# A change to a kernel

A Trainium2 kernel in Tile for eight cores. Each change is traced through the code before it is run; then its result is given, and at the end why.

## The inputs

From the reference program:

~~~python
kernel_name = 'mk_conv_preact_d2_conv_nchw512_2547f3'
~~~

The reference program's inputs, by name, type and shape, before any split over the cores:

~~~text
x: bfloat16 [4, 512, 64, 64]
L0_conv_norm_g: bfloat16 [512]
L0_conv_norm_b: bfloat16 [512]
L0_conv_in_proj_w: bfloat16 [512, 128]
L0_conv_conv_w: bfloat16 [256, 4]
L0_conv_conv_b: bfloat16 [256]
L0_conv_x_proj_w: bfloat16 [40, 256]
L0_conv_dt_proj_w: bfloat16 [256, 8]
L0_conv_dt_proj_b: bfloat16 [256]
L0_conv_A_log: bfloat16 [256, 16]
L0_conv_D_param: bfloat16 [256]
L0_conv_out_proj_w: bfloat16 [128, 256]
L0_conv_proj_w: bfloat16 [512, 512]
L0_conv_proj_b: bfloat16 [512]
L0_conv_skip_scale: bfloat16 [1]
L1_conv_w_qkv: bfloat16 [1536, 512]
L1_conv_b_qkv: bfloat16 [1536]
L1_conv_w_out: bfloat16 [512, 512]
L1_conv_b_out: bfloat16 [512]
~~~

## The kernel

This version passes the check below.

~~~python
import concourse.bass as bass
from concourse import mybir
F32 = mybir.dt.float32
BF = mybir.dt.bfloat16
A = mybir.AluOpType
AF = mybir.ActivationFunctionType
AX = mybir.AxisListType
GROUPS = [list(range(8))]
NB, L, BLK, NBLK, CH, NCH, CT, NS = 4, 4096, 1024, 4, 2048, 2, 256, 16
TT = BLK // 128
EXPSET = "natural_log_exp_and_others"
def input_shard_spec():
    return {}
def kernel(tc, ins, outs):
    with tc.manual_schedule(engines={mybir.EngineType.Activation}):
        _kernel(tc, ins, outs)
def _kernel(tc, ins, outs):
    nc = tc.nc
    from contextlib import ExitStack
    with ExitStack() as es:
        wp = es.enter_context(tc.tile_pool(name="wp", bufs=1))
        sp = es.enter_context(tc.tile_pool(name="sp", bufs=1))
        pp = es.enter_context(tc.psum_pool(name="pp", bufs=1))
        _body(tc, nc, ins, outs[0], wp, sp, pp)
def _body(tc, nc, ins, out, wp, sp, pp):
    v, s, g, t, sy = nc.vector, nc.scalar, nc.gpsimd, nc.tensor, nc.sync
    xv = ins["x"][:, :, :, :].rearrange("b c h w -> b c (h w)")
    ov = out[:, :, :, :].rearrange("b c h w -> b c (h w)")
    pid = sy.partition_id()
    hoff = (pid & 1) * 128
    ooff = 128 - hoff
    def W(shape, name, dt=BF):
        return wp.tile(shape, dt, name=name)
    def S(shape, name, bufs=1, dt=BF, tag=None):
        return sp.tile(shape, dt, name=name, tag=tag or name, bufs=bufs)
    def M():
        return pp.tile([128, 512], F32, name="m", tag="m", bufs=2)
    def MB():
        return pp.tile([128, 8, 128], BF, name="m", tag="m", bufs=2)
    def tok_load(b):
        xt = S([128, 4, NCH, CT], "xt", 2)
        for k in range(NCH):
            src = xv[b].rearrange("(ck p) l -> p ck l", p=128)
            sy.dma_start(out=xt[:, :, k, :], in_=src[:, :, bass.ds(pid * CT + k * CH, CT)])
        return xt
    xts = {0: tok_load(0)}
    def load(shape, name, src, dt=BF):
        tl = W(shape, name, dt)
        sy.dma_start(out=tl[:], in_=src)
        return tl
    inw = [
        load([128, 128], "inw0", ins["L0_conv_in_proj_w"][bass.ds(hoff, 128), :]),
        load([128, 128], "inw1", ins["L0_conv_in_proj_w"][bass.ds(ooff, 128), :]),
        load([128, 128], "inwz", ins["L0_conv_in_proj_w"][bass.ds(hoff + 256, 128), :]),
    ]
    offs = [hoff, ooff]
    cw = [load([128, 4], f"cw{i}", ins["L0_conv_conv_w"][bass.ds(o, 128), :]) for i, o in enumerate(offs)]
    def col(name, key, off):
        return load([128, 1], name, ins[key][bass.ds(off, 128)].unsqueeze(1))
    cb = [col(f"cb{i}", "L0_conv_conv_b", o) for i, o in enumerate(offs)]
    xp = [load([40, 128], f"xp{i}", ins["L0_conv_x_proj_w"][:, bass.ds(o, 128)]) for i, o in enumerate(offs)]
    dtw = load([128, 8], "dtw", ins["L0_conv_dt_proj_w"][bass.ds(hoff, 128), :])
    dtb = col("dtb", "L0_conv_dt_proj_b", hoff)
    alog = load([128, 16], "alog", ins["L0_conv_A_log"][bass.ds(hoff, 128), :])
    dpar = col("dpar", "L0_conv_D_param", hoff)
    def ch4(name, key):
        return load([128, 4], name, ins[key][:].rearrange("(k p) -> p k", p=128))
    ng = ch4("ng", "L0_conv_norm_g")
    nb = ch4("nb", "L0_conv_norm_b")
    pb = ch4("pb", "L0_conv_proj_b")
    bo = ch4("bo", "L1_conv_b_out")
    bv = load([128, 4], "bv", ins["L1_conv_b_qkv"][1024:1536].rearrange("(k p) -> p k", p=128))
    skb = load([128, 1], "skb", ins["L0_conv_skip_scale"][:].unsqueeze(0).broadcast_to([128, 1]))
    bqk = W([128, 1024], "bqk")
    g.memset(bqk[:], 0.0)
    sy.dma_start(out=bqk[0:1, :], in_=ins["L1_conv_b_qkv"][0:1024].unsqueeze(0))
    opw = load([128, 256], "opw", ins["L0_conv_out_proj_w"][:, :])
    def load_rows(key):
        src = ins[key][:, :].rearrange("(k p) c -> p k c", p=128)
        tl = S([128, src.shape[1], 512], "stg", tag="jc")
        sy.dma_start(out=tl[:], in_=src)
        return tl
    s.preload_act_table_set(EXPSET)
    idn = W([128, 128], "idn")
    g.memset(idn[:], 1.0)
    g.affine_select(idn[:], idn[:], pattern=[[-1, 128]], compare_op=A.is_equal, fill=0.0, base=0, channel_multiplier=1)
    ones = W([128, 128], "ones")
    g.memset(ones[:], 1.0 / 512)
    e0 = W([128, 128], "e0")
    g.memset(e0[:], 0.0)
    g.memset(e0[0:1, :], 1.0)
    gm = W([128, 128], "gm", F32)
    g.memset(gm[:], 1.0 / 128)
    gmv = gm[:].rearrange("p (a b) -> p a b", b=16)
    g.affine_select(gmv, gmv, pattern=[[-16, 8], [0, 16]], compare_op=A.is_ge, fill=0.0, base=0, channel_multiplier=1)
    g.affine_select(gmv, gmv, pattern=[[16, 8], [0, 16]], compare_op=A.is_ge, fill=0.0, base=15, channel_multiplier=-1)
    eps5 = W([128, 1], "eps5", F32)
    g.memset(eps5[:], 1e-5)
    one1 = W([128, 1], "one1", F32)
    g.memset(one1[:], 1.0)
    mt = W([128, 4, 128], "mt")
    g.memset(mt[:], 0.0)
    def f32col(name, src, n=1):
        tl = W([128, n], name, F32)
        v.tensor_copy(tl[:], src[:])
        return tl
    cwf = [f32col(f"cwf{i}", cw[i], 4) for i in range(2)]
    cbf = [f32col(f"cbf{i}", cb[i]) for i in range(2)]
    dtbf = f32col("dtbf", dtb)
    ngf, nbf = f32col("ngf", ng, 4), f32col("nbf", nb, 4)
    bof, bvf = f32col("bof", bo, 4), f32col("bvf", bv, 4)
    an = W([128, 16], "an", F32)
    s.activation(an[:], alog[:], AF.Exp)
    v.tensor_scalar(an[:], an[:], -1.0, None, A.mult)
    ddiag = W([128, 128], "ddiag")
    v.tensor_scalar(ddiag[:], idn[:], dpar[:, 0:1], None, A.mult)
    sdiag = W([128, 128], "sdiag")
    v.tensor_scalar(sdiag[:], idn[:], skb[:, 0:1], None, A.mult)
    wx, wc, xpt = [], [], []
    for hf in range(2):
        ws = S([128, 4, 128], f"ws{hf}", tag="ja" if hf else "jb")
        for j in range(4):
            v.tensor_scalar(ws[:, j, :], inw[hf][:], cwf[hf][:, j : j + 1], None, A.mult)
        ps = MB()
        for j in range(4):
            t.transpose(ps[:, j, :], ws[:, j, :], idn[:])
        tl = W([128, 4, 128], f"wx{hf}")
        v.tensor_copy(tl[:], ps[:, 0:4, :])
        wx.append(tl)
    ps = MB()
    t.transpose(ps[:, 0, :], inw[2][:], idn[:])
    for hf in range(2):
        t.transpose(ps[:, 1 + hf, 0:40], xp[hf][:], idn[0:40, 0:40])
    t.transpose(ps[0:8, 3, :], dtw[:], idn[:])
    wz = W([128, 128], "wz")
    v.tensor_copy(wz[:], ps[:, 0, :])
    for hf in range(2):
        tl = W([128, 32], f"xpt{hf}")
        v.tensor_copy(tl[:], ps[:, 1 + hf, 8:40])
        xpt.append(tl)
    dtwt = W([8, 128], "dtwt")
    v.tensor_copy(dtwt[:], ps[0:8, 3, :])
    ps = M()
    for hf in range(2):
        t.matmul(ps[:, hf * 128 : hf * 128 + 128], xp[hf][0:8, :], dtwt[:], start=True, stop=True)
    for hf in range(2):
        tl = W([128, 128], f"wc{hf}")
        v.tensor_copy(tl[:], ps[:, hf * 128 : hf * 128 + 128])
        wc.append(tl)
    opt = W([128, 2, 128], "opt")
    prt = W([128, 4, 512], "prt")
    qkt = W([128, 4, 1536], "qkt")
    wot = W([128, 4, 512], "wot")
    pbias = W([128, 4], "pbias", F32)
    def weights_job():
        ps = MB()
        for h in range(2):
            t.transpose(ps[:, h, :], opw[:, h * 128 : h * 128 + 128], idn[:])
        v.tensor_copy(opt[:], ps[:, 0:2, :])
        yield
        raw = S([128, 4, 512], "prraw", tag="ja")
        prw = load_rows("L0_conv_proj_w")
        for o2 in range(2):
            ps = MB()
            for o in range(2):
                for ck in range(4):
                    t.transpose(ps[:, o * 4 + ck, :], prw[:, o2 * 2 + o, ck * 128 : ck * 128 + 128], idn[:])
            for o in range(2):
                ot = o2 * 2 + o
                v.tensor_copy(raw[:, :, ot * 128 : ot * 128 + 128], ps[:, o * 4 : o * 4 + 4, :])
            yield
        psb = M()
        for ot in range(4):
            for ck in range(4):
                t.matmul(psb[:, ot : ot + 1], raw[:, ck, ot * 128 : ot * 128 + 128], nb[:, ck : ck + 1], start=ck == 0, stop=ck == 3)
        v.tensor_tensor(pbias[:], psb[:, 0:4], pb[:], A.add)
        yield
        gt = S([128, 4, 512], "prg", tag="jb")
        for ck in range(4):
            v.tensor_scalar(gt[:, ck, :], raw[:, ck, :], ngf[:, ck : ck + 1], None, A.mult)
        psw = M()
        for ck in range(4):
            t.matmul(psw[:], ones[:], gt[:, ck, :], start=ck == 0, stop=ck == 3)
        for ck in range(4):
            v.tensor_tensor(prt[:, ck, :], gt[:, ck, :], psw[:], A.subtract)
        yield
        qkw = load_rows("L1_conv_w_qkv")
        for o2 in range(6):
            ps = MB()
            for o in range(2):
                for ck in range(4):
                    t.transpose(ps[:, o * 4 + ck, :], qkw[:, o2 * 2 + o, ck * 128 : ck * 128 + 128], idn[:])
            for o in range(2):
                ot = o2 * 2 + o
                v.tensor_copy(qkt[:, :, ot * 128 : ot * 128 + 128], ps[:, o * 4 : o * 4 + 4, :])
            yield
        wow = load_rows("L1_conv_w_out")
        wo2 = S([128, 4, 512], "wo2", tag="ja")
        for o in range(4):
            g.tensor_copy(wo2[:, o, :].rearrange("q (h d) -> q h d", h=8), wow[:, o, :].rearrange("q (d h) -> q h d", h=8))
        for o2 in range(2):
            ps = MB()
            for o in range(2):
                for p in range(4):
                    t.transpose(ps[:, o * 4 + p, :], wo2[:, o2 * 2 + o, p * 128 : p * 128 + 128], idn[:])
            for o in range(2):
                ot = o2 * 2 + o
                v.tensor_copy(wot[:, :, ot * 128 : ot * 128 + 128], ps[:, o * 4 : o * 4 + 4, :])
            yield
    def gather(dst, src, pattern):
        with tc.collective(replica_groups=GROUPS, shared_outs=[dst], sems=1) as cc:
            inc = cc.remote_dma_broadcast_einops(dst, src, remote_sem=cc.sems[0], repeat=pattern)
            cc.wait_inc(cc.sems[0], inc, acquire=[dst])
    def alltoall(pairs, full):
        with tc.collective(replica_groups=GROUPS, shared_outs=[full], sems=1) as cc:
            inc = 0
            for dst, src in pairs:
                inc += cc.remote_dma_broadcast_einops(dst, src, remote_sem=cc.sems[0], rearrange="R p S i -> S p R i")
            cc.wait_inc(cc.sems[0], inc, acquire=[full])
    def group_stats(xt3, nm):
        st6 = S([128, 4, 6], "st6", 2, F32)
        for ck in range(4):
            v.bn_stats(st6[:, ck, :], xt3[:, ck, :])
        mv = S([128, 4, 2], "mv", 2, F32)
        for ck in range(4):
            v.bn_aggr(mv[:, ck, :], st6[:, ck, :])
        my = S([128, 4, 2], "my" + nm, 2, F32)
        sq = S([128, 4], "sq4", 2, F32)
        v.tensor_tensor(sq[:], mv[:, :, 0], mv[:, :, 0], A.mult)
        v.tensor_copy(my[:, :, 0], mv[:, :, 0])
        v.tensor_tensor(my[:, :, 1], sq[:], mv[:, :, 1], A.add)
        sg = S([128, 8, 8], "sg" + nm, 2, F32)
        gather(sg[:], my[:].rearrange("p a b -> p (a b)"), "R p f -> S p R f")
        yield
        ps = M()
        for r in range(8):
            t.matmul(ps[:, 0:8], gm[:], sg[:, r, :], start=r == 0, stop=r == 7)
        gs = S([128, 4, 2], "gs", 2, F32)
        v.tensor_copy(gs[:], ps[:, 0:8].rearrange("p (a b) -> p a b", b=2))
        ab = S([128, 2, 4], "ab" + nm, 2, F32)
        var = S([128, 4], "var4", 2, F32)
        v.tensor_tensor(var[:], gs[:, :, 0], gs[:, :, 0], A.mult)
        v.tensor_tensor(var[:], gs[:, :, 1], var[:], A.subtract)
        s.activation(var[:], var[:], AF.Ln, bias=eps5[:, 0:1])
        s.activation(ab[:, 0, :], var[:], AF.Exp, scale=-0.5)
        v.scalar_tensor_tensor(ab[:, 1, :], gs[:, :, 0], -1.0, ab[:, 0, :], A.mult, A.mult)
        yield ab
    xns, xncs = {}, {}
    def front(b):
        xt = xts[b]
        xt3 = xt[:].rearrange("p c k i -> p c (k i)")
        ab = None
        for r in group_stats(xt3, "x"):
            if r is None:
                yield
            else:
                ab = r
        xf = S([128, 4, 512], "xf", tag="ja")
        for ck in range(4):
            v.tensor_scalar(xf[:, ck, :], xt3[:, ck, :], ab[:, 0, ck : ck + 1], ab[:, 1, ck : ck + 1], A.mult, A.add)
        sq = S([128, 4, 512], "xsq", tag="jb")
        v.tensor_tensor(sq[:], xf[:], xf[:], A.mult)
        yield
        pm = M()
        for ck in range(4):
            t.matmul(pm[:], ones[:], xf[:, ck, :], start=ck == 0, stop=ck == 3)
        pe = M()
        for ck in range(4):
            t.matmul(pe[:], ones[:], sq[:, ck, :], start=ck == 0, stop=ck == 3)
        mb = S([128, 512], "mb")
        v.tensor_copy(mb[:], pm[:])
        var = S([128, 512], "varx", 1, F32)
        s.activation(var[:], pm[:], AF.Square)
        v.tensor_tensor(var[:], pe[:], var[:], A.subtract)
        yield
        s.activation(var[:], var[:], AF.Ln, bias=eps5[:, 0:1])
        rs = S([128, 512], "rs")
        s.activation(rs[:], var[:], AF.Exp, scale=-0.5)
        v.tensor_tensor(xf[:], xf[:], mb[:].unsqueeze(1).broadcast_to([128, 4, 512]), A.subtract)
        yield
        v.tensor_tensor(xf[:], xf[:], rs[:].unsqueeze(1).broadcast_to([128, 4, 512]), A.mult)
        xd = S([128, 4, 2, 512], "xd", tag="jc")
        xn = S([128, 4, 512], "xn", 2)
        for ck in range(4):
            v.tensor_scalar(xn[:, ck, :], xf[:, ck, :], ngf[:, ck : ck + 1], nbf[:, ck : ck + 1], A.mult, A.add)
        for d in range(2):
            v.tensor_copy(xd[:, :, d, :], xn[:])
        xns[b] = xn
        yield
        xnc = S([128, 3 + L], "xnc", 2)
        v.memset(xnc[:, 0:3], 0.0)
        dst = xnc[:, 3 : 3 + L].rearrange("p (k r i) -> p k r i", k=NCH, r=8)
        src = xd[:].rearrange("p c d (k i) -> p k (c d) i", k=NCH)
        alltoall([(dst[:, k], src[:, k]) for k in range(NCH)], xnc[:])
        xncs[b] = xnc
        if b + 1 < NB:
            xts[b + 1] = tok_load(b + 1)
        yield
    preps = {}
    def prep(b, k):
        xnc = xncs[b]
        xc = [S([128, BLK], f"xc{i}", 2 - i) for i in range(2)]
        zs = S([128, BLK], "zs", 2)
        for hf in range(2):
            for q in range(2):
                ps = M()
                o = k * BLK + q * 512
                for j in range(4):
                    t.matmul(ps[:], wx[hf][:, j, :], xnc[:, o + j : o + j + 512], start=j == 0, stop=j == 3)
                s.activation(xc[hf][:, q * 512 : q * 512 + 512], ps[:], AF.Silu, bias=cbf[hf][:, 0:1])
        for q in range(2):
            ps = M()
            o = k * BLK + q * 512 + 3
            t.matmul(ps[:], wz[:], xnc[:, o : o + 512], start=True, stop=True)
            s.activation(zs[:, q * 512 : q * 512 + 512], ps[:], AF.Silu)
        s.preload_act_table_set(EXPSET)
        yield
        dt = S([128, BLK], "dt", 2, F32)
        dtx = S([128, BLK], "dtx")
        for q in range(2):
            sl = slice(q * 512, q * 512 + 512)
            ps = M()
            for hf in range(2):
                t.matmul(ps[:], wc[hf][:], xc[hf][:, sl], start=hf == 0, stop=hf == 1)
            e = S([128, 512], "spe", 1, F32)
            s.activation(e[:], ps[:], AF.Exp, bias=dtbf[:, 0:1])
            v.tensor_scalar(e[:], e[:], 1e13, None, A.min)
            s.activation(e[:], e[:], AF.Ln, bias=one1[:, 0:1])
            v.scalar_tensor_tensor(dt[:, sl], ps[:], dtbf[:, 0:1], e[:], A.add, A.max)
            g.tensor_tensor(dtx[:, sl], dt[:, sl], xc[0][:, sl], A.mult)
            yield
        ps = M()
        for j in range(TT):
            for hf in range(2):
                t.matmul(ps[:, j * 32 : j * 32 + 32], xc[hf][:, j * 128 : j * 128 + 128], xpt[hf][:], start=hf == 0, stop=hf == 1)
        bct = S([128, TT, 32], "bct", 2)
        s.activation(bct[:], ps[:, 0 : TT * 32].rearrange("p (a b) -> p a b", b=32), AF.Copy)
        yield
        ps = MB()
        for j in range(TT):
            t.transpose(ps[:, j, :], dtx[:, j * 128 : j * 128 + 128], idn[:])
        dtxt = S([128, TT, 128], "dtxt", 2)
        s.activation(dtxt[:], ps[:], AF.Copy)
        preps[b, k] = (xc[0], zs, dt, dtxt, bct)
        yield
    hall = W([128, NS, BLK], "hall")
    das, dgs, ys, ygs = {}, {}, {}, {}
    steps = [(b, k, n) for b in range(NB) for k in range(NBLK) for n in range(NS)]
    def do_exp(i):
        b, k, n = steps[i]
        da = S([128, BLK], "da", 4, F32)
        s.activation(da[:], preps[b, k][2][:], AF.Exp, scale=an[:, n : n + 1])
        das[i] = da
    def do_diag(i):
        b, k, n = steps[i]
        bct = preps[b, k][4]
        dg = S([128, 2, TT, 128], "dg", 3)
        for c in range(2):
            o = dg[:, c, :, :]
            src = bct[:, :, c * 16 + n].unsqueeze(2).broadcast_to([128, TT, 128])
            g.affine_select(o, src, pattern=[[0, TT], [-1, 128]], compare_op=A.is_equal, fill=0.0, base=0, channel_multiplier=1)
        dgs[i] = dg
    def do_scan(i):
        b, k, n = steps[i]
        dtxt = preps[b, k][3]
        dg, da = dgs[i], das.pop(i)
        for q in range(2):
            u = pp.tile([128, 512], F32, name="u", tag="u", bufs=3)
            for j in range(4):
                t.matmul(u[:, j * 128 : j * 128 + 128], dtxt[:, q * 4 + j, :], dg[:, 0, q * 4 + j, :], start=True, stop=True)
            if q == 1:
                init = hall[:, n, 511:512]
            elif k > 0:
                init = hall[:, n, BLK - 1 : BLK]
            else:
                init = 0.0
            sl = slice(q * 512, q * 512 + 512)
            v.tensor_tensor_scan(hall[:, n, sl], da[:, sl], u[:], init, A.mult, A.add)
    def do_out(i):
        b, k, n = steps[i]
        xc, zs = preps[b, k][0], preps[b, k][1]
        if n == 0:
            ys[b, k] = [pp.tile([128, 512], F32, name="y", tag="y", bufs=2) for _ in range(2)]
            for q in range(2):
                t.matmul(ys[b, k][q][:], ddiag[:], xc[:, q * 512 : q * 512 + 512], start=True, stop=False, skip_group_check=True)
        y = ys[b, k]
        hp = pp.tile([128, TT, 128], BF, name="hp", tag="hp", bufs=1)
        for j in range(TT):
            t.transpose(hp[:, j, :], hall[:, n, j * 128 : j * 128 + 128], idn[:])
        ht = S([128, TT, 128], "ht", 2)
        s.activation(ht[:], hp[:], AF.Copy)
        dg = dgs.pop(i)
        for j in range(TT):
            t.matmul(y[j // 4][:, (j % 4) * 128 : (j % 4) * 128 + 128], ht[:, j, :], dg[:, 1, j, :], start=False, stop=n == NS - 1, skip_group_check=True)
        if n == NS - 1:
            if k % 2 == 0:
                ygs[b, k // 2] = S([128, CH], "yg", 1)
            yg = ygs[b, k // 2]
            for q in range(2):
                o = (k % 2) * BLK + q * 512
                v.tensor_tensor(yg[:, o : o + 512], y[q][:], zs[:, q * 512 : q * 512 + 512], A.mult)
            if k % 2 == 1:
                jobs.append(post1(b, k // 2))
    x1s = {}
    obs = [nc.dram_tensor(f"ob{b}", [8, 128, 2048], BF) for b in range(NB)]
    def post1(b, k):
        ya = S([128, 8, CT], "ya", 1)
        alltoall([(ya[:], ygs[b, k][:].rearrange("p (r i) -> p r i", r=8))], ya[:])
        yield
        xd, xt = xns[b], xts[b]
        if k == 0:
            x1s[b] = S([128, 4, NCH, CT], "x1", 1)
        x1 = x1s[b]
        ym = S([128, 4, CT], "ym", 1)
        for c2 in range(2):
            ps = M()
            for cc in range(2):
                c = c2 * 2 + cc
                o = ps[:, cc * CT : cc * CT + CT]
                for h in range(2):
                    t.matmul(o, opt[:, h, :], ya[:, c * 2 + h, :], start=h == 0, stop=False)
                t.matmul(o, sdiag[:], xd[:, c, k * CT : k * CT + CT], start=False, stop=True)
            s.activation(ym[:, c2 * 2 : c2 * 2 + 2, :], ps[:].rearrange("p (a b) -> p a b", a=2), AF.Copy)
            yield
        sq = S([128, 4, CT], "ysq", 1)
        v.tensor_tensor(sq[:], ym[:], ym[:], A.mult)
        ps = M()
        for z, src in enumerate((ym, sq)):
            for c in range(4):
                t.matmul(ps[:, z * CT : z * CT + CT], ones[:], src[:, c, :], start=c == 0, stop=c == 3)
        var = S([128, CT], "vary", 1, F32)
        s.activation(var[:], ps[:, 0:CT], AF.Square)
        v.tensor_tensor(var[:], ps[:, CT : 2 * CT], var[:], A.subtract)
        yield
        s.activation(var[:], var[:], AF.Ln, bias=eps5[:, 0:1])
        s.activation(var[:], var[:], AF.Exp, scale=-0.5)
        for o2 in range(2):
            ps = M()
            for oo in range(2):
                ot = o2 * 2 + oo
                for ck in range(4):
                    t.matmul(ps[:, oo * CT : oo * CT + CT], prt[:, ck, ot * 128 : ot * 128 + 128], ym[:, ck, :], start=ck == 0, stop=ck == 3)
            tm = S([128, 2, CT], "tm", 1, F32)
            v.tensor_tensor(tm[:], ps[:].rearrange("p (a b) -> p a b", a=2), var[:].unsqueeze(1).broadcast_to([128, 2, CT]), A.mult)
            for oo in range(2):
                ot = o2 * 2 + oo
                v.scalar_tensor_tensor(x1[:, ot, k, :], tm[:, oo, :], pbias[:, ot : ot + 1], xt[:, ot, k, :], A.add, A.add)
            yield
        if k == NCH - 1:
            jobs.append(post2(b))
    def post2(b):
        x13 = x1s[b][:].rearrange("p c k i -> p c (k i)")
        ab = None
        for r in group_stats(x13, "y"):
            if r is None:
                yield
            else:
                ab = r
        xg = S([128, 4, 512], "xg", tag="ja")
        for ck in range(4):
            v.tensor_scalar(xg[:, ck, :], x13[:, ck, :], ab[:, 0, ck : ck + 1], ab[:, 1, ck : ck + 1], A.mult, A.add)
        yield
        qk = S([128, 4, 1024], "qk", tag="jc")
        for tt in range(4):
            for hf in range(2):
                ps = M()
                for ck in range(4):
                    t.matmul(ps[:], xg[:, ck, tt * 128 : tt * 128 + 128], qkt[:, ck, hf * 512 : hf * 512 + 512], start=ck == 0, stop=False)
                t.matmul(ps[:], e0[:], bqk[:, hf * 512 : hf * 512 + 512], start=False, stop=True)
                s.activation(qk[:, tt, hf * 512 : hf * 512 + 512], ps[:], AF.Relu)
                yield
        ps = M()
        for p in range(4):
            for tt in range(4):
                t.matmul(ps[:, p * 128 : p * 128 + 128], qk[:, tt, p * 128 : p * 128 + 128], qk[:, tt, 512 + p * 128 : 512 + p * 128 + 128], start=tt == 0, stop=tt == 3)
        kq = S([128, 4, 64], "kq", 2)
        psv = ps[:].rearrange("p (a b) -> p a b", a=4)
        v.tensor_copy(kq[0:64], psv[0:64, :, 0:64])
        v.tensor_copy(kq[64:128], psv[64:128, :, 64:128])
        kg = S([128, 8, 256], "kg", tag="je")
        gather(kg[:], kq[:].rearrange("p a b -> p (a b)"), "R p f -> S p R f")
        yield
        vt = S([128, 4, 512], "vt", tag="jb")
        for p in range(4):
            ps = M()
            for ck in range(4):
                t.matmul(ps[:], qkt[:, ck, 1024 + p * 128 : 1024 + p * 128 + 128], xg[:, ck, :], start=ck == 0, stop=ck == 3)
            s.activation(vt[:, p, :], ps[:], AF.Identity, bias=bvf[:, p : p + 1])
            yield
        ps = M()
        for r in range(8):
            t.matmul(ps[:, 0:256], idn[:], kg[:, r, :], start=r == 0, stop=r == 7)
        psv = ps[:, 0:256].rearrange("p (a b) -> p a b", a=4)
        n4 = S([128, 4], "n4", 2, F32)
        v.reduce_sum(n4[:], psv, axis=AX.X)
        v.tensor_scalar(n4[:], n4[:], 1e-6, None, A.add)
        v.reciprocal(n4[:], n4[:])
        for hh in range(2):
            q = slice(hh * 64, hh * 64 + 64)
            v.tensor_tensor(mt[q, :, hh * 64 : hh * 64 + 64], psv[q], n4[q].unsqueeze(2).broadcast_to([64, 4, 64]), A.mult)
        yield
        gw = S([128, 4, 512], "gw", tag="jd")
        for p in range(4):
            ps = M()
            t.matmul(ps[:], mt[:, p, :], wot[:, p, :], start=True, stop=True)
            s.activation(gw[:, p, :], ps[:], AF.Copy)
            if p % 2:
                yield
        fin = S([128, 4, 512], "fin", tag="je")
        for ot in range(4):
            ps = M()
            for p in range(4):
                t.matmul(ps[:], gw[:, p, ot * 128 : ot * 128 + 128], vt[:, p, :], start=p == 0, stop=p == 3)
            v.scalar_tensor_tensor(fin[:, ot, :], ps[:], bof[:, ot : ot + 1], x13[:, ot, :], A.add, A.add)
            yield
        ob = obs[b]
        gather(ob[:, :, :], fin[:].rearrange("p a b -> p (a b)"), "R p f -> S R p f")
        yield
        for r in range(8):
            for k in range(NCH):
                o = k * CH + r * CT
                dst = ov[b].rearrange("(ck p) l -> p ck l", p=128)[:, :, o : o + CT]
                src = ob[r, :, :].rearrange("p (c k i) -> p c k i", c=4, k=NCH)[:, :, k, :]
                sy.dma_start(out=dst, in_=src)
        yield
    jobs = [weights_job()]
    pjobs = []
    def advance(lst, n):
        while n > 0 and lst:
            try:
                next(lst[0])
                n -= 1
            except StopIteration:
                lst.pop(0)
    def drain(gen):
        for _ in gen:
            pass
    drain(front(0))
    drain(prep(0, 0))
    LA, LD = 3, 2
    N = len(steps)
    for i in range(min(LA, N)):
        do_exp(i)
    for i in range(min(LD, N)):
        do_diag(i)
    for i in range(N + 1):
        if i < N:
            b, k, n = steps[i]
            if n == 0:
                if k < NBLK - 1:
                    pjobs.append(prep(b, k + 1))
                elif b + 1 < NB:
                    pjobs.append(prep(b + 1, 0))
                if k == 1 and b + 1 < NB:
                    jobs.append(front(b + 1))
            if n >= 2:
                advance(pjobs, 1)
            if n == NS - LA - 1:
                advance(pjobs, 100)
            if i + LD < N:
                do_diag(i + LD)
            do_scan(i)
        if i > 0:
            do_out(i - 1)
        if i + LA < N:
            do_exp(i + LA)
        advance(jobs, 1 if len(jobs) < 2 else 2)
    while jobs:
        advance(jobs, 1)
~~~

## The check

Each version is built for the chip and then run in the instruction-level simulator with its race detector on. The run must end, and the outputs must be finite and agree with the reference within bounds. A version can fail by a data race, a semaphore race, a deadlock, NaN or inf, wrong values, a read of memory that it has not written, or a refusal by the build. The simulator fills memory that was never written with NaN and refuses most reads of bytes that still belong to an earlier tile. Tile gives a tile its slot at its first write; tiles of one tag take their slots in the order in which the code first writes them, while other ready work may be reordered; a deadlock over slots is found when the kernel is built. The race detector takes semaphore waits and drains, with what follows from them, as order. Queue order serves between TensorE's matmuls and transposes, except in the row-tile case below; on another engine it does not order a compute instruction's write after an earlier compute instruction's read, whatever the distance. It also counts as data races, when nothing orders them, two engines on one PSUM bank and 32-partition quadrant, reads included; two matmuls from different row tiles of one tiling mode into one bank and quadrant; and two Pool instructions in which different Q7 cores both read or both write the same 16 partitions, the cores being counted from each operand's start partition. A wait on an engine's compute instruction covers its earlier compute instructions. Most reads of SBUF or PSUM bytes last written under another tensor's name are refused, padding included.

## Change 1, to the kernel above

~~~diff
--- before.py
+++ after.py
@@ -75,10 +75,10 @@
     g.memset(bqk[:], 0.0)
     sy.dma_start(out=bqk[0:1, :], in_=ins["L1_conv_b_qkv"][0:1024].unsqueeze(0))
     opw = load([128, 256], "opw", ins["L0_conv_out_proj_w"][:, :])
-    def load_rows(key):
+    def load_rows(key, k0=0, n=4):
         src = ins[key][:, :].rearrange("(k p) c -> p k c", p=128)
-        tl = S([128, src.shape[1], 512], "stg", tag="jc")
-        sy.dma_start(out=tl[:], in_=src)
+        tl = S([128, n, 512], "stg", tag="jc")
+        sy.dma_start(out=tl[:], in_=src[:, k0 : k0 + n, :])
         return tl
     s.preload_act_table_set(EXPSET)
     idn = W([128, 128], "idn")
@@ -184,12 +184,13 @@
         for ck in range(4):
             v.tensor_tensor(prt[:, ck, :], gt[:, ck, :], psw[:], A.subtract)
         yield
-        qkw = load_rows("L1_conv_w_qkv")
         for o2 in range(6):
+            if o2 % 2 == 0:
+                qkw = load_rows("L1_conv_w_qkv", o2 * 2, 4)
             ps = MB()
             for o in range(2):
                 for ck in range(4):
-                    t.transpose(ps[:, o * 4 + ck, :], qkw[:, o2 * 2 + o, ck * 128 : ck * 128 + 128], idn[:])
+                    t.transpose(ps[:, o * 4 + ck, :], qkw[:, (o2 % 2) * 2 + o, ck * 128 : ck * 128 + 128], idn[:])
             for o in range(2):
                 ot = o2 * 2 + o
                 v.tensor_copy(qkt[:, :, ot * 128 : ot * 128 + 128], ps[:, o * 4 : o * 4 + 4, :])
@@ -333,8 +334,8 @@
         for j in range(TT):
             for hf in range(2):
                 t.matmul(ps[:, j * 32 : j * 32 + 32], xc[hf][:, j * 128 : j * 128 + 128], xpt[hf][:], start=hf == 0, stop=hf == 1)
-        bct = S([128, TT, 32], "bct", 2)
-        s.activation(bct[:], ps[:, 0 : TT * 32].rearrange("p (a b) -> p a b", b=32), AF.Copy)
+        bct = S([128, NS, 2, TT], "bct", 2)
+        s.activation(bct[:], ps[:, 0 : TT * 32].rearrange("p (j c n) -> p n c j", c=2, n=NS), AF.Copy)
         yield
         ps = MB()
         for j in range(TT):
@@ -343,39 +344,37 @@
         s.activation(dtxt[:], ps[:], AF.Copy)
         preps[b, k] = (xc[0], zs, dt, dtxt, bct)
         yield
-    hall = W([128, NS, BLK], "hall")
-    das, dgs, ys, ygs = {}, {}, {}, {}
+    carry = [W([128, NS], f"carry{i}") for i in range(2)]
+    das, dgs, hs, ys, ygs = {}, {}, {}, {}, {}
     steps = [(b, k, n) for b in range(NB) for k in range(NBLK) for n in range(NS)]
     def do_exp(i):
         b, k, n = steps[i]
-        da = S([128, BLK], "da", 4, F32)
+        da = S([128, BLK], "da", 5, F32)
         s.activation(da[:], preps[b, k][2][:], AF.Exp, scale=an[:, n : n + 1])
         das[i] = da
     def do_diag(i):
         b, k, n = steps[i]
         bct = preps[b, k][4]
-        dg = S([128, 2, TT, 128], "dg", 3)
-        for c in range(2):
-            o = dg[:, c, :, :]
-            src = bct[:, :, c * 16 + n].unsqueeze(2).broadcast_to([128, TT, 128])
-            g.affine_select(o, src, pattern=[[0, TT], [-1, 128]], compare_op=A.is_equal, fill=0.0, base=0, channel_multiplier=1)
-        dgs[i] = dg
+        if n % 2:
+            return
+        dg = S([128, 2, 2, TT, 128], "dg", 2)
+        g.affine_select(
+            dg[:].rearrange("p n c j t -> p (n c j) t"),
+            bct[:, n : n + 2].rearrange("p n c j -> p (n c j)").unsqueeze(2).broadcast_to([128, 4 * TT, 128]),
+            pattern=[[0, 4 * TT], [-1, 128]], compare_op=A.is_equal, fill=0.0, base=0, channel_multiplier=1)
+        dgs[i], dgs[i + 1] = dg[:, 0], dg[:, 1]
     def do_scan(i):
         b, k, n = steps[i]
         dtxt = preps[b, k][3]
         dg, da = dgs[i], das.pop(i)
-        for q in range(2):
-            u = pp.tile([128, 512], F32, name="u", tag="u", bufs=3)
-            for j in range(4):
-                t.matmul(u[:, j * 128 : j * 128 + 128], dtxt[:, q * 4 + j, :], dg[:, 0, q * 4 + j, :], start=True, stop=True)
-            if q == 1:
-                init = hall[:, n, 511:512]
-            elif k > 0:
-                init = hall[:, n, BLK - 1 : BLK]
-            else:
-                init = 0.0
-            sl = slice(q * 512, q * 512 + 512)
-            v.tensor_tensor_scan(hall[:, n, sl], da[:, sl], u[:], init, A.mult, A.add)
+        u = pp.tile([128, BLK], F32, name="u", tag="u", bufs=2)
+        for j in range(TT):
+            t.matmul(u[:, j * 128 : j * 128 + 128], dtxt[:, j, :], dg[:, 0, j, :], start=True, stop=True)
+        cr = carry[(b * NBLK + k) % 2][:, n : n + 1]
+        h = hs[i] = S([128, BLK], "h", 3)
+        v.tensor_tensor_scan(h[:], da[:], u[:], cr if k > 0 else 0.0, A.mult, A.add)
+        if k < NBLK - 1:
+            g.tensor_copy(carry[(b * NBLK + k + 1) % 2][:, n : n + 1], h[:, BLK - 1 : BLK])
     def do_out(i):
         b, k, n = steps[i]
         xc, zs = preps[b, k][0], preps[b, k][1]
@@ -384,9 +383,10 @@
             for q in range(2):
                 t.matmul(ys[b, k][q][:], ddiag[:], xc[:, q * 512 : q * 512 + 512], start=True, stop=False, skip_group_check=True)
         y = ys[b, k]
-        hp = pp.tile([128, TT, 128], BF, name="hp", tag="hp", bufs=1)
+        h = hs.pop(i)
+        hp = pp.tile([128, TT, 128], BF, name="hp", tag="m", bufs=2)
         for j in range(TT):
-            t.transpose(hp[:, j, :], hall[:, n, j * 128 : j * 128 + 128], idn[:])
+            t.transpose(hp[:, j, :], h[:, j * 128 : j * 128 + 128], idn[:])
         ht = S([128, TT, 128], "ht", 2)
         s.activation(ht[:], hp[:], AF.Copy)
         dg = dgs.pop(i)
@@ -537,7 +537,7 @@
             pass
     drain(front(0))
     drain(prep(0, 0))
-    LA, LD = 3, 2
+    LA, LD = 4, 2
     N = len(steps)
     for i in range(min(LA, N)):
         do_exp(i)
~~~

### Trace

1. The diff, hunk by hunk.
   - `load_rows` gains `k0` and `n`. The `stg` tile (tag `jc`) becomes `[128, n, 512]`, and the DMA reads `src[:, k0 : k0 + n, :]`.
   - In `weights_job`, the qkv weights arrive in three loads of four row blocks, indexed `(o2 % 2) * 2 + o`.
   - `bct` changes from `[128, TT, 32]` to `[128, NS, 2, TT]`, filled by a permuted ACT copy.
   - `hall` goes. Two `carry` tiles, a dict `hs` and a tag `h` with 3 slots come in. `da` goes to 5 slots.
   - `dg` covers two steps in `[128, 2, 2, TT, 128]` with 2 slots and one `affine_select`.
   - `u` becomes `[128, BLK]` F32 with 2 slots. There is one scan per step and a Pool copy into `carry`.
   - `hp` moves to tag `m`. `LA` becomes 4.

2. The loads. For `o2` = 0, 2, 4 the start is `o2 * 2` = 0, 4, 8, with four blocks each, so 12 in all. At `o2=1, o=1` the local index is 3 and the global one 3. At `o2=3, o=0` it is local 2 and global 6, which equals `o2 * 2 + o`. At `o2=5, o=1` it is local 3 and global 11. The other two callers take `k0=0, n=4` on 512 rows, which is the whole tensor. Tag `jc` has one slot. The second `qkw` waits for the transposes of `o2=1`, which are earlier in the code. The tag's largest user is now `xd` or `qk` at 8 KiB.

3. Space. SBUF per partition: `hall` gave back 32 KiB and `jc` 4 KiB. `h` costs 6 KiB, the fifth `da` 4 KiB, `dg` 16 instead of 12 KiB, and `carry` is small. Use falls by about 22 KiB. PSUM: `m` 2 banks, `u` 2 × 4 KiB = 4 banks, `y` 2 banks. The total is 8 banks, exactly full, with `hp` no longer holding its own.

4. `bct` contents. The matmuls write column `j*32 + c*16 + n`, since `xpt` holds 16 B columns and then 16 C columns. The view `"p (j c n) -> p n c j"` with c=2, n=16 gives j=8, with steps 1, 16, 32. The output has shape `[128, 16, 2, 8]`, and both sides agree. That is three free dims, within a 4-D operand, and a ScalarE read of fp32 PSUM is legal.

5. `dg` contents. `bct[:, n : n + 2]` flattens to 32 contiguous values per partition, and `4 * TT` = 32. The output `"p n c j t -> p (n c j) t"` flattens in the same order. The pattern `[[0, 32], [-1, 128]]` with multiplier 1 keeps p == t, so each 128-column block is a diagonal. `dgs[i]` is `dg[:, 0]`, so `dg[:, 0, j, :]` later picks c=0 (B) and `dg[:, 1, j, :]` picks c=1 (C). Odd steps return early. `n` even means i+1 lies in the same block, so `dgs[i + 1]` is right.

6. Are two `dg` slots a deadlock? At even i, `do_diag(i + LD)` first writes pair (i+2, i+3) while pair (i, i+1) is live. Pair (i-2, i-1) still has its last reader, `do_out(i - 1)`, later in the code.
   - The slot is given at the first write, and that Pool instruction must follow the matmuls of `do_out(i-1)`. These need h(i-1), an `m` slot, ACT's `ht` copy and pair (i-2, i-1).
   - h(i-1) needs scan(i-1), whose `u` came from the old pair and whose carry was copied 16 steps before.
   - The ACT instructions ahead of `ht(i-1)` are setup, prep work, jobs, the earlier `ht` copies and exps up to i+3. da(i+3) needs the slot of da(i-2), freed by scan(i-2).
   - The Pool instruction behind the blocked one is the carry copy of step i, which `do_out(i-1)` does not need.
   - Nothing on that chain reads pair (i+2, i+3), so there is no cycle. It costs waiting only.

7. `hp` in tag `m`: can another `m` tile be held across it? Every `M()`/`MB()` tile in `prep`, `front`, `post1`, `post2` and `weights_job` has its last reader before the next `yield`. The widest case is `pm` with `pe`: both are open, then `v.tensor_tensor(var[:], pe[:], var[:], A.subtract)` ends them before the yield. An `hp` first written in the next iteration therefore waits only on readers that precede it in code. ACT keeps code order, and that agrees. `hp` is 8 × 128 × 2 = 2 KiB, one bank, the same kind as `MB()`.

8. Written-bits in shared banks. Transposes leave bits in an `m` bank, but each `M()` group opens with `start=True`. In `u`, eight matmuls per tile each start and stop on their own 128 columns, four per bank, and nothing adds later, so clearing a bank's bits harms nothing. `y`, the long accumulation, keeps banks that `hp` and `u` never share.

9. The scan over 1024 columns. `u[:]` spans two banks. The Trainium skill, on its page of advanced engine details, says one instruction may read several PSUM banks. It has one PSUM tensor input, one SBUF tensor input `da`, and a `[128, 1]` bf16 initial, the kind `hall` gave earlier. Could TensorE write a bank that VectorE is scanning? The other `u` slot occupies other banks, and reuse waits for the scan through the tile's release.

10. `carry` values. Block index m = 4b + k. At k=0, `carry[1][:, n]` is written from `h[:, 1023]`. At k=1, index 1 is read and `carry[0]` written; k=2 reads 0 and writes 1; k=3 reads 1 and writes nothing. Next b: k=0 uses 0.0. Every column read was written by the block before, in bf16 as `hall` stored it. The mid-block rounding at column 511 is gone, so values differ only by less rounding.

11. Ordering on `carry` and `h`. The Pool write of `carry[1][:, n]` at k=2 follows the DVE read at k=1, a cross-engine write after read that the tile tracker covers with a semaphore. Pool instructions all start at partition 0 with 128 partitions, so the cores line up. `h` has 3 slots: at scan(i), h(i-1) is live and h(i-3) has been read by its transposes and its carry copy, both earlier in code.

12. Lookahead. Prep yields five times and starts advancing at n=2; the forced drain is now at `NS - LA - 1` = 11. `do_exp(i + 4)` first reaches the next block at n=12, and `do_diag` at n=14. Both find `preps`. `do_diag` reads `preps[b, k][4]` even for odd n, which exists by then. The job count is unchanged: `weights_job` yields as often, so `yg` and `post1` keep their spacing.

13. Weighing. No step yields a fault. The riskiest accesses are the two-slot `dg`, closed by `do_out(i - 1)` needing only the older pair, and the PSUM total of exactly 8 banks, closed by `hp` with `tag="m", bufs=2`. The two-bank scan operand comes next. The forecast is that the version passes.

Verdict before the run: it passes the check (chance of passing: 86 in 100).

### Result

The version passed the check.

## Why change 1 passed

A near version was refused by the build:

~~~text
ValueError: Not enough space for pool "sp" with 148.8125 kb per partition, max_allocated=0 in MemoryType.SB. There was 144.78125 kb per partition left
Pool allocated at kernel.py:30
~~~

From that version to this one:

~~~diff
--- before.py
+++ after.py
@@ -345,7 +345,6 @@
         preps[b, k] = (xc[0], zs, dt, dtxt, bct)
         yield
-    hall = W([128, NS, BLK], "hall")
     carry = [W([128, NS], f"carry{i}") for i in range(2)]
-    das, dgs, ys, ygs = {}, {}, {}, {}
+    das, dgs, hs, ys, ygs = {}, {}, {}, {}, {}
     steps = [(b, k, n) for b in range(NB) for k in range(NBLK) for n in range(NS)]
     def do_exp(i):
@@ -373,7 +372,8 @@
             t.matmul(u[:, j * 128 : j * 128 + 128], dtxt[:, j, :], dg[:, 0, j, :], start=True, stop=True)
         cr = carry[(b * NBLK + k) % 2][:, n : n + 1]
-        v.tensor_tensor_scan(hall[:, n, :], da[:], u[:], cr if k > 0 else 0.0, A.mult, A.add)
+        h = hs[i] = S([128, BLK], "h", 3)
+        v.tensor_tensor_scan(h[:], da[:], u[:], cr if k > 0 else 0.0, A.mult, A.add)
         if k < NBLK - 1:
-            g.tensor_copy(carry[(b * NBLK + k + 1) % 2][:, n : n + 1], hall[:, n, BLK - 1 : BLK])
+            g.tensor_copy(carry[(b * NBLK + k + 1) % 2][:, n : n + 1], h[:, BLK - 1 : BLK])
     def do_out(i):
         b, k, n = steps[i]
@@ -384,7 +384,8 @@
                 t.matmul(ys[b, k][q][:], ddiag[:], xc[:, q * 512 : q * 512 + 512], start=True, stop=False, skip_group_check=True)
         y = ys[b, k]
+        h = hs.pop(i)
         hp = pp.tile([128, TT, 128], BF, name="hp", tag="m", bufs=2)
         for j in range(TT):
-            t.transpose(hp[:, j, :], hall[:, n, j * 128 : j * 128 + 128], idn[:])
+            t.transpose(hp[:, j, :], h[:, j * 128 : j * 128 + 128], idn[:])
         ht = S([128, TT, 128], "ht", 2)
         s.activation(ht[:], hp[:], AF.Copy)
~~~

The place most easily broken is SBUF space, and the rule is in the message: pool `sp` must fit in what remains per partition. The near version kept `hall = W([128, NS, BLK], "hall")`, and 16 × 1024 bf16 values are 32 KiB in `wp`. `sp` then asked for 148.8125 KiB with 144.78125 left, 4.03125 KiB too much.

The passing version deletes that line and writes each scan into `h = hs[i] = S([128, BLK], "h", 3)`, three slots of 2 KiB. By that arithmetic `sp` needs 154.8125 KiB, 176.78125 are left, and 21.96875 are spare. These totals are derived from the message and the differing lines; they are not printed by a run.

Dropping `hall` is sound because its two later uses are replaced. The next block's start comes from the Pool copy of `h[:, BLK - 1 : BLK]` into the other `carry` tile, read only when `k > 0`. The transposes read `h = hs.pop(i)` one step after the scan. At scan i the slot sought is that of h(i-3), whose transposes and carry copy stand earlier in the code. `u` in four PSUM banks fits because `hp` takes `tag="m", bufs=2`: 2 + 4 + 2 = 8.

The trace in hindsight. The forecast was right. Step 3 decided it: 32 + 4 KiB returned against 6 + 4 + 4 added gives the fall of about 22 KiB. The spare after the change is that fall plus what the earlier kernel had free, so the 21.96875 KiB spare derived from the near version's message fits an earlier kernel that was almost full.

Step 8 is false in "Transposes leave bits in an `m` bank": the PSUM page says a transpose with 1- or 2-byte output sets none and clears the bank's bits, and these write bf16. Its conclusion stands through `start=True`. Step 11 overstates that all Pool instructions cover 128 partitions: `g.memset(e0[0:1, :], 1.0)` covers one. It starts at partition 0 too, so the cores still line up.

The pass settles for the build and simulator the doubts of step 6 (two `dg` slots) and step 9 (one scan over two banks); no chip run is shown. No step rested on left-out lines.

To carry over. When a change enlarges rotating tiles while replacing a large resident buffer, add both sides per partition and confirm that the resident allocation is really deleted. Then check that each of its later readers has a new source whose slot outlives the read.
